# A change to a kernel

A Trainium2 kernel in raw Bass. Each change is traced through the code before it is run; then its result is given, and at the end why.

## The inputs

From the reference program:

~~~python
kernel_name = 'mk_adj_resnorm_d2_adj_r2_a21315'
_drawn_inputs = setup_inputs
def setup_inputs(seed: int=0):
    np.random.seed(seed)
    _w = jnp.asarray
    def _rec_inputs():
        import jax
        import jax.numpy as jnp
        _gk = jax.random.key(seed)
        x = -0.000929 + 1 * jax.random.normal(jax.random.fold_in(_gk, 1), (4096, 128), jnp.float32)
        _a = jax.random.bernoulli(jax.random.fold_in(_gk, 2), 0.000976562, (4096, 4096))
        _af = _a.astype(jnp.float32)
        adj = _af
        return (x, adj)
    x, adj = _rec_inputs()
    def _L0_gnn_setup():
        import jax, jax.numpy as jnp
        import numpy as np
        N, D = (4096, 128)
        EDGE_PROB = 0.005
        COS_EPS = 1e-08
        key = jax.random.key(seed)
        kx, ka = jax.random.split(key)
        x = jax.random.normal(kx, (N, D), dtype=jnp.float32)
        adj = (jax.random.uniform(ka, (N, N)) < EDGE_PROB).astype(jnp.float32)
        return {'t': jnp.float32(0.0), 'x': x, 'adj': adj, 'alpha': jnp.float32(0.5), 'beta': jnp.float32(1.0)}
    _L0_gnn_all = _L0_gnn_setup()
    _L0_gnn_in = {k: v for k, v in _L0_gnn_all.items() if k in ('t', 'alpha', 'beta')}
    del _L0_gnn_all
    def _L1_gnn_setup():
        import jax, jax.numpy as jnp
        import numpy as np
        N = 8192
        IN_DIM = 128
        OUT_DIM = 128
        key = jax.random.key(seed)
        k1, k2, k3 = jax.random.split(key, 3)
        X = jax.random.normal(k1, (N, IN_DIM), dtype=jnp.float32)
        adjm = jax.random.uniform(k2, (N, N), dtype=jnp.float32)
        stdv = float(np.sqrt(2.0 / (IN_DIM + OUT_DIM)))
        weights = jax.random.uniform(k3, (IN_DIM, OUT_DIM), dtype=jnp.float32, minval=-stdv, maxval=stdv)
        return {'X': X, 'adjm': adjm, 'weights': weights}
    _L1_gnn_all = _L1_gnn_setup()
    _L1_gnn_in = {k: v for k, v in _L1_gnn_all.items() if k in ('weights',)}
    del _L1_gnn_all
    return {'x': x, 'adj': adj, 'L0_gnn_t': _L0_gnn_in['t'], 'L0_gnn_alpha': _L0_gnn_in['alpha'], 'L0_gnn_beta': _L0_gnn_in['beta'], 'L1_gnn_weights': _L1_gnn_in['weights']}
def setup_inputs(seed=0):
    import zlib
    import numpy as np
    out = dict(_drawn_inputs(seed))
    spreads = {}
    factors = {}
    for name, (base, spread) in spreads.items():
        noise = np.random.default_rng([zlib.crc32(name.encode()), seed]).standard_normal(out[name].shape)
        drawn = base * np.exp(spread * noise) if base else spread * noise
        out[name] = jnp.asarray(drawn.astype(out[name].dtype))
    for name, factor in factors.items():
        out[name] = (out[name] * factor).astype(out[name].dtype)
    return out
~~~

## The kernel

This version passes the check below. Parts that the changes do not touch are left out, as marked.

~~~python
from contextlib import ExitStack
import concourse.bass as bass
from concourse import mybir
ALU = mybir.AluOpType
ACT = mybir.ActivationFunctionType
AX = mybir.AxisListType
F32 = mybir.dt.float32
F16 = mybir.dt.float16
F8 = mybir.dt.float8e4
U8 = mybir.dt.uint8
U32 = mybir.dt.uint32
I32 = mybir.dt.int32
P = 128
K = 4
BANK = 512
BYTE_ONE = 64
BYTE_F8 = 2.0
XN_SCALE = 64.0
E_SCALE = 4096.0
X_SCALE = 4096.0
W_SCALE = 128.0
LN_EPS = 1e-5
MIN_NORM = 1e-8
LOWEST = -3.0e38
def two_layer_gnn(nc, x, adj, alpha, beta, weights, out):
    N, D = x.shape
    R = N // P
    B = R // K
    CH = 1024
    C = N // CH
    TC = CH // P
    H = N // BANK
    TH = BANK // P
    LAG = 3
    TB = 4
    EXP_ORDER = (2, 3, 0, 1)
    ATTEND_ORDER = (0, 4, 1, 5, 2, 6, 3, 7)
    X_ORDER = (0, 2, 1, 3)
    G = 4
    assert D == P and C == 4 and H == 8 and R == 32 and B == 8
    with ExitStack() as ctx:
        def sb(name, shape, dt):
            return ctx.enter_context(nc.sbuf_tensor(name, shape, dt))
        def psum(name, shape, dt):
            return ctx.enter_context(nc.psum_tensor(name, shape, dt))
        def sem(name):
            return ctx.enter_context(nc.semaphore(name))
        packT = sb("packT", [P, R, CH // K], U32)
        stage = sb("stage", [P, G, N // K], U32)
# ... lines 50 to 52 left out
        x_parts = sb("x_parts", [P, R, 2 * D], F16)
# ... lines 54 to 56 left out
        scores = sb("scores", [P, 2, N], F32)
        u = sb("u", [P, R, D], F32)
        eT_parts = sb("eT_parts", [P, TB, 2, BANK], F16)
        e_parts = sb("e_parts", [P, 2, 2, CH], F16)
        eTx = sb("eTx", [P, 2, 2, 2 * TC, P], F16)
        ident = sb("ident", [P, P], F32)
        col = sb("col", [P, 30], F32)
        packed = sb("packed", [P, 2, CH // K], U32)
        norm = sb("norm", [P, R], F32)
# ... lines 66 to 73 left out
        def c(n):
            return col[:, n:n + 1]
        alpha_c, beta_c, e_alpha, sigma, u_scale, abs_beta = (c(n) for n in range(6))
        neg_max = [c(6), c(29)]
        total, r_total, gain = (c(n) for n in range(7, 10))
# ... lines 79 to 87 left out
        ps_e = psum("ps_e", [P, 4, BANK], F32)
        ps_acc = psum("ps_acc", [P, BANK], F32)
        ps_at = psum("ps_at", [P, BANK], F32)
        x_loaded = [sem(f"x_loaded{q}") for q in range(C)]
# ... lines 92 to 107 left out
        sign_done = sem("sign_done")
# ... lines 109 to 120 left out
        u_init = sem("u_init")
        cast_done = sem("cast_done")
        pack_step = sem("pack_step")
        packed_done = sem("packed_done")
        adj_turned = sem("adj_turned")
# ... lines 126 to 130 left out
        e_turned = sem("e_turned")
        e_hi = sem("e_hi")
        e_lo = sem("e_lo")
        ex_hi = sem("ex_hi")
        ex_lo = sem("ex_lo")
        ex_turned = [sem(f"ex_turned{n}") for n in range(2)]
        attn_part = sem("attn_part")
        u_half = sem("u_half")
        attn_read = sem("attn_read")
        total_done = sem("total_done")
        deg_done = sem("deg_done")
        deg_root = sem("deg_root")
        dis_done = sem("dis_done")
# ... lines 144 to 176 left out
        attn_ps = [ps_acc[:, :], ps_e[:, 3, :]]
# ... lines 178 to 182 left out
        words = [adj_bytes[:, q, :].bitcast(U32).rearrange("p (i w) -> p i w", i=C) for q in range(2)]
        packed_f = [packed[:, q, :].bitcast(F32) for q in range(2)]
        stage8 = [stage[:, n, :].bitcast(F8).rearrange("p (b i k) -> p b i k", b=B, k=K) for n in range(G)]
        def score_bank(h, start):
            return ps_e[:, h - 2 if h < 4 else h - 4, :] if start and h % 4 >= 2 else ps_s[:, h % 2, :]
        block = ctx.enter_context(nc.Block())
        @block.sync
        def _(sp):
            sp.dma_start(x_b[:, 0:2, :], x_v[:, 0:2, :]).then_inc(x_loaded[0], 16)
            sp.dma_start(alpha_c, alpha.rearrange("(a o) -> a o", o=1).to_broadcast([P, 1])).then_inc(small_loaded, 16)
            sp.dma_start(beta_c, beta.rearrange("(a o) -> a o", o=1).to_broadcast([P, 1])).then_inc(small_loaded, 16)
            for q in range(1, C):
                sp.dma_start(x_b[:, 2 * q:2 * q + 2, :], x_v[:, 2 * q:2 * q + 2, :]).then_inc(x_loaded[q], 16)
            sp.dma_start(wts_early, weights).then_inc(w_loaded, 16)
            def land_piece(b, k, i):
                sp.dma_start(land[:, i, :], adj_v[b, k, :, i * CH:(i + 1) * CH]).then_inc(land_full[i], 16)
            def turn_ex(r, q, n):
                sp.wait_ge(ex_lo, 2 * r + (n + 1))
                sp.dma_start_transpose(eTx[:, q, n, :, :],
                                       e_parts[:, n, :, :].rearrange("p a j -> p (a j)")).wait_op(
                                           x_loaded[0], 16, "sem-ge").then_inc(ex_turned[n], 16)
            for i in range(C):
                land_piece(0, 0, i)
            for k in range(1, K):
                for i in range(C):
                    sp.wait_ge(cast_done, (k - 1) * C + i + 1)
                    land_piece(0, k, i)
                    if k == K - 1 and i == 1:
                        turn_ex(0, 0, 1)
                if k == K - 2:
                    turn_ex(0, 0, 0)
                if k == K - 1:
                    turn_ex(1, 1, 0)
            with sp.Fori(1, B) as b:
                for k in range(K):
                    r, q = b * K + (k - 3), (k + 1) % 2
                    for i in range(C):
                        sp.wait_ge(cast_done, b * (K * C) + ((k - 1) * C + i + 1))
                        land_piece(b, k, i)
                        if i == 1:
                            turn_ex(r, q, 1)
                    turn_ex(r + 1, 1 - q, 0)
            for r in (R - 3, R - 2, R - 1):
                turn_ex(r, r % 2, 1)
                if r < R - 1:
                    turn_ex(r + 1, (r + 1) % 2, 0)
            sp.wait_ge(e_turned, R * TB)
            sp.wait_ge(ex_lo, 2 * R)
            sp.dma_start(wts, weights).then_inc(w_loaded, 16)
            with sp.Fori(0, B - 1) as b:
                sp.wait_ge(out_done, b * K + K)
                sp.dma_start(out_v[b], u_b[:, b, :]).then_inc(out_stored, 16)
            for part, r in ((slice(0, 3 * D), R - 1), (slice(3 * D, 4 * D), R)):
                sp.wait_ge(out_done, r)
                sp.dma_start(out_v[B - 1, :, part], u_b[:, B - 1, part]).then_inc(out_stored, 16)
            sp.wait_ge(out_stored, 16 * (B + 1))
        @block.gpsimd
        def _(pool):
# ... lines 241 to 245 left out
            def unit_rows(q):
                pool.wait_ge(rnorm_done, q + 1)
                nc.gpsimd.tensor_tensor(
                    early[:, q * CH:(q + 1) * CH].rearrange("p (r d) -> p r d", d=D), x_keep[:, q * TC:(q + 1) * TC, :],
                    norm_r[:, q * TC:(q + 1) * TC].unsqueeze(2).to_broadcast([P, TC, D]),
                    ALU.mult).then_inc(xn_done[q], 1)
            def sign_block(r, q, first=False):
                if not first:
                    pool.wait_ge(s_done, r * H - H)
                nc.gpsimd.tensor_tensor(xn_signed[:, q, :, :], xn_parts[:, :, bass.ds(r * P, P)],
                                        sign_beta.unsqueeze(2).to_broadcast([P, 2, P]), ALU.mult).then_inc(signed, 1)
            def pack(r, q, first=False):
                pool.wait_ge(cast_done, r * C + C)
                if not first:
                    pool.wait_ge(adj_turned, r - 1)
                nc.gpsimd.tensor_tensor(packed[:, q, :], words[q][:, 0, :], words[q][:, 1, :],
                                        ALU.add).then_inc(pack_step, 1)
                pool.wait_ge(pack_step, 2 * r + 1)
                nc.gpsimd.tensor_tensor(packed[:, q, :], packed[:, q, :], words[q][:, 2, :],
                                        ALU.add).then_inc(pack_step, 1)
                pool.wait_ge(pack_step, 2 * r + 2)
                nc.gpsimd.tensor_tensor(packed[:, q, :], packed[:, q, :], words[q][:, 3, :],
                                        ALU.add).then_inc(packed_done, 1)
            def ex_high(r, q, n, first=False):
                pool.wait_ge(exp_done, r * C + (n + 1))
                if not first:
                    pool.wait_ge(ex_turned[n], r * 16)
                nc.gpsimd.tensor_scalar(e_parts[:, n, 0, :], scores[:, q, (n + 2) * CH:(n + 3) * CH], E_SCALE, 1.0,
                                        ALU.mult, ALU.mult).wait_op(sign_done, 1, "sem-ge").then_inc(ex_hi, 1)
            unit_rows(1)
            unit_rows(3)
            pool.wait_ge(sign_done, 1)
            pool.wait_ge(xnt_lo, 1)
            sign_block(0, 0, first=True)
            sign_block(1, 1, first=True)
            pool.wait_ge(scales_done, 1)
            for n, q in enumerate(X_ORDER):
                x_q, u_q = x_keep[:, q * TC:(q + 1) * TC, :], u[:, q * TC:(q + 1) * TC, :]
                x_both = x_parts[:, q * TC:(q + 1) * TC, :]
                nc.gpsimd.tensor_scalar(u_q, x_q, x_up, 1.0, ALU.mult, ALU.mult).then_inc(x_scaled, 1)
                nc.gpsimd.tensor_scalar(x_both[:, :, 0:D], x_q, x_up, 1.0, ALU.mult, ALU.mult).then_inc(x_hi, 1)
                pool.wait_ge(x_scaled, n + 1)
                pool.wait_ge(x_hi, n + 1)
                nc.gpsimd.tensor_tensor(x_both[:, :, D:2 * D], u_q, x_both[:, :, 0:D], ALU.subtract).then_inc(x_lo, 1)
                if n == 0:
                    pack(0, 0, first=True)
                    ex_high(0, 0, 0, first=True)
                    ex_high(0, 0, 1, first=True)
                if n == 2:
                    sign_block(2, 0)
            pack(1, 1, first=True)
            ex_high(1, 1, 0)
            ex_high(1, 1, 1)
            pool.wait_ge(sigma_done, 1)
            for n, q in enumerate(X_ORDER):
                pool.wait_ge(x_lo, n + 1)
                v = u[:, q * TC:(q + 1) * TC, :].rearrange("p r d -> p (r d)")
                nc.gpsimd.tensor_scalar(v, v, u_scale, 1.0, ALU.mult, ALU.mult).then_inc(u_init, 1)
            sign_block(3, 1)
            pack(2, 0)
            ex_high(2, 0, 0)
            ex_high(2, 0, 1)
            with pool.Fori(2, R - 3, 2) as r:
                sign_block(r + 2, 0)
                pack(r + 1, 1)
                ex_high(r + 1, 1, 0)
                ex_high(r + 1, 1, 1)
                sign_block(r + 3, 1)
                pack(r + 2, 0)
                ex_high(r + 2, 0, 0)
                ex_high(r + 2, 0, 1)
            pack(R - 1, 1)
            pool.wait_ge(dis_done, 1)
            for q in range(C):
                y_q = x_keep[:, q * TC:(q + 1) * TC, :]
                nc.gpsimd.tensor_tensor(y_q, y_q, norm_r[:, q * TC:(q + 1) * TC].unsqueeze(2).to_broadcast([P, TC, D]),
                                        ALU.mult).then_inc(y_done, 1)
                pool.wait_ge(y_done, q + 1)
                nc.gpsimd.tensor_scalar(y_parts[:, q * TC:(q + 1) * TC, 0, :], y_q, 1.0, 1.0,
                                        ALU.mult, ALU.mult).then_inc(y_hi, 1)
                if q < 2:
                    ex_high(R - 1, 1, q)
        @block.scalar
        def _(act):
            def squares(q):
                act.wait_ge(x_loaded[q], 16)
                nc.scalar.activation(early[:, q * CH:(q + 1) * CH],
                                     x_keep[:, q * TC:(q + 1) * TC, :].rearrange("p r d -> p (r d)"),
                                     ACT.Square).then_inc(squares_done, 1)
            def block_squares(q):
                act.wait_ge(x_loaded[q], 16)
                for r in range(q * TC, (q + 1) * TC):
                    ins = nc.scalar.activation(early[:, r * P:(r + 1) * P], x_keep[:, r, :], ACT.Square,
# ... lines 339 to 344 left out
            def cast(r, q, i, first=False):
                if not first:
                    act.wait_ge(packed_done, r - 1)
                act.wait_ge(land_full[i], r * 16 + 16)
                nc.scalar.activation(adj_bytes[:, q, i * CH:(i + 1) * CH], land[:, i, :], ACT.Copy,
                                     scale=float(BYTE_ONE >> i), accum_out=deg[:, i, bass.ds(r, 1)]).then_inc(cast_done, 1)
# ... lines 351 to 367 left out
            act.wait_ge(small_loaded, 32)
            nc.scalar.activation(e_alpha, alpha_c, ACT.Exp, scale=-1.0).then_inc(alpha_exp, 1)
            act.wait_ge(scales_done, 1)
            cast(1, 1, 1, first=True)
            def exps(r, q, i):
                if i == EXP_ORDER[0]:
                    act.wait_ge(max_done, r + 1)
                piece = scores[:, q, i * CH:(i + 1) * CH]
                nc.scalar.activation(piece, piece, ACT.Exp, bias=neg_max[q], scale=abs_beta,
                                     accum_out=csum[:, q, i:i + 1]).then_inc(exp_done, 1)
            def e_high(r, b, start=False):
                act.wait_ge(e_turned, r * TB + (b + 1))
                if not start:
                    act.wait_ge(attn_part, r * H + (ATTEND_ORDER.index(b) + 1 - H))
                nc.scalar.activation(eT_parts[:, b, 0, :], ps_e[:, b % 2, :], ACT.Copy,
                                     scale=E_SCALE).then_inc(e_hi, 1)
            def row(r, q, start=False):
                for h in range(H):
                    if h % 2 == 0:
                        e_high(r, h // 2, start)
                    if h < C:
                        cast(r + 2, q, h)
                    else:
                        exps(r + 1, 1 - q, EXP_ORDER[h - C])
            exps(0, 0, 2)
            cast(1, 1, 2, first=True)
            exps(0, 0, 3)
            exps(0, 0, 0)
            cast(1, 1, 3, first=True)
            exps(0, 0, 1)
            row(0, 0, start=True)
            row(1, 1)
            with act.Fori(2, R - 3, 2) as r:
                row(r, 0)
                row(r + 1, 1)
            e_high(R - 2, 0)
            act.wait_ge(deg_done, 1)
            nc.scalar.activation(dis[:, :], dis[:, :], ACT.Sqrt).then_inc(deg_root, 1)
            e_high(R - 2, 1)
            nc.scalar.activation(table_loads[1], eps_c, ACT.Exp)
            for h in range(C, H):
                if h % 2 == 0:
                    e_high(R - 2, h // 2)
                exps(R - 1, 1, EXP_ORDER[h - C])
            for b in range(TB):
                e_high(R - 1, b)
                if b == 0:
                    nc.scalar.activation(table_loads[2], eps_c, ACT.Sqrt)
            def root(r, q, base):
                act.wait_ge(var_done, r + (base + 1))
                nc.scalar.activation(std[:, q:q + 1], var[q], ACT.Sqrt, bias=eps_c).then_inc(std_done, 1)
            def turned_out(r, n):
                act.wait_ge(x1_done, r + 1)
                nc.scalar.activation(u[:, r, :], x1_now[:, n, :], ACT.Copy).then_inc(x1_kept, 1)
                act.wait_ge(x1_turned, r + 1)
                nc.scalar.activation(x1t[:, n % 2, :], ps_s[:, n % 2, 0:P], ACT.Copy).then_inc(x1t_done, 1)
            def xw_high(r, n):
                act.wait_ge(xw_done, r + 1)
# ... lines 426 to 442 left out
            def sum_high(r, n):
                act.wait_ge(rows_done, r + (R + 1))
                nc.scalar.activation(summed[:, n % 2, :], ps_e[:, n, 0:D], ACT.Copy, scale=w_down).then_inc(hi_scaled, 1)
# ... lines 446 to 455 left out
        def _(dve):
# ... lines 457 to 478 left out
            def unit_rows(q):
                dve.wait_ge(rnorm_done, q + 1)
                nc.vector.tensor_tensor(
                    early[:, q * CH:(q + 1) * CH].rearrange("p (r d) -> p r d", d=D), x_keep[:, q * TC:(q + 1) * TC, :],
                    norm_r[:, q * TC:(q + 1) * TC].unsqueeze(2).to_broadcast([P, TC, D]),
                    ALU.mult).then_inc(xn_done[q], 1)
# ... lines 485 to 519 left out
            def store_adj(r):
                dve.wait_ge(adj_turned, r + 1)
                nc.vector.tensor_copy(packT[:, r, :], ps_at[:, 0:CH // K].bitcast(U32)).then_inc(adj_stored, 1)
            def mask(r, q, h, start=False):
                dve.wait_ge(s_done, r * H + (h + 1))
                if not start and h < TB:
                    dve.wait_ge(e_turned, r * TB + (h + 1 - 2 * TB))
                if not start and h >= TB:
                    dve.wait_ge(ex_lo, 2 * r + (h // 2 - 1 - 4))
                dve.wait_ge(cast_done, r * C + (h // 2 + 1))
                o = h * BANK
                nc.vector.tensor_tensor_reduce(
                    scores[:, q, o:o + BANK].rearrange("p (k q) -> p k q", k=K),
                    score_bank(h, r == 0 if start else False).rearrange("p (k q) -> p k q", k=K),
                    adj_bytes[:, q, o:o + BANK].rearrange("p (q k) -> p k q", k=K),
                    1.0 / (XN_SCALE * XN_SCALE * (BYTE_ONE >> (h // 2))), LOWEST, ALU.mult, ALU.max, cmax[:, q, h:h + 1]
                ).wait_op(sign_done, 1, "sem-ge").then_inc(scores_done, 1)
            def row_max(r, q):
                dve.wait_ge(scores_done, r * H + H)
                nc.vector.tensor_reduce(top, cmax[:, q, :], AX.X, ALU.max, negate=True).then_inc(top_done, 1)
                dve.wait_ge(top_done, r + 1)
                nc.vector.tensor_scalar(neg_max[q], top, abs_beta, None, ALU.mult).then_inc(max_done, 1)
            def e_low(r, b):
                dve.wait_ge(e_hi, r * TB + (b + 1))
                nc.vector.scalar_tensor_tensor(eT_parts[:, b, 1, :], ps_e[:, b % 2, :], E_SCALE,
                                               eT_parts[:, b, 0, :], ALU.mult, ALU.subtract).then_inc(e_lo, 1)
            def ex_low(r, q, n):
                dve.wait_ge(ex_hi, 2 * r + (n + 1))
                nc.vector.scalar_tensor_tensor(e_parts[:, n, 1, :], scores[:, q, (n + 2) * CH:(n + 3) * CH], E_SCALE,
                                               e_parts[:, n, 0, :], ALU.mult, ALU.subtract).then_inc(ex_lo, 1)
            def attn_add(r, q):
                dve.wait_ge(attn_part, r * H + H)
                dve.wait_ge(total_done, 3 * r + 3)
                nc.vector.scalar_tensor_tensor(u[:, r, :], attn_ps[q][:, 0:D], gain, u[:, r, :],
                                               ALU.mult, ALU.add).then_inc(u_half, 1)
                dve.wait_ge(u_half, r + 1)
                nc.vector.scalar_tensor_tensor(u[:, r, :], attn_ps[q][:, D:2 * D], gain, u[:, r, :],
                                               ALU.mult, ALU.add).then_inc(attn_read, 1)
            def total_step(r, q, n, start=False):
                if n == 0:
                    dve.wait_ge(exp_done, r * C + C)
                    ins = nc.vector.tensor_reduce(total, csum[:, q, :], AX.X, ALU.add)
                elif n == 1:
                    dve.wait_ge(total_done, 3 * r + 1)
                    ins = nc.vector.reciprocal(r_total, total)
                else:
                    dve.wait_ge(total_done, 3 * r + 2)
                    if not start:
                        dve.wait_ge(attn_read, r)
                    ins = nc.vector.tensor_scalar(gain, r_total, attn_scale, None, ALU.mult)
                ins.then_inc(total_done, 1)
# ... lines 571 to 586 left out
            def stage_block(r, n, pieces=range(C)):
                for i in pieces:
                    nc.vector.tensor_scalar(stage[:, n, i * CH // K:(i + 1) * CH // K], packT[:, r, :], i,
                                            BYTE_ONE * 0x01010101, ALU.logical_shift_left,
                                            ALU.bitwise_and).then_inc(staged, 1)
            def degrees(n):
                if n < C - 1:
                    link(nc.vector.scalar_tensor_tensor(dis[:, :], deg[:, n + 1, :], float(2 << n),
                                                        dis[:, :] if n else deg[:, 0, :], ALU.mult, ALU.add))
                if n == C - 2:
                    nc.vector.tensor_scalar(dis[:, :], dis[:, :], 1.0 / BYTE_ONE, 1.0,
                                            ALU.mult, ALU.max).then_inc(deg_done, 1)
                if n == C - 1:
                    dve.wait_ge(deg_root, 1)
                    link(nc.vector.reciprocal(dis[:, :], dis[:, :]))
                    nc.vector.tensor_scalar(norm_r[:, :], dis[:, :], x_up, None, ALU.mult).then_inc(dis_done, 1)
                    nc.vector.tensor_scalar(dis_out[:, :], dis[:, :], dif_scale, None, ALU.mult).then_inc(dis_done, 1)
            def y_low(q):
                dve.wait_ge(y_hi, q + 1)
                nc.vector.tensor_tensor(y_parts[:, q * TC:(q + 1) * TC, 1, :], x_keep[:, q * TC:(q + 1) * TC, :],
                                        y_parts[:, q * TC:(q + 1) * TC, 0, :], ALU.subtract).then_inc(y_lo, 1)
            def row(r, q, start=False, second=False, last_two=False):
                for h in range(H):
                    if last_two and h == 0:
                        degrees(0)
                        degrees(1)
                        degrees(2)
                    if last_two and h == 2:
                        degrees(3)
                    if h < C:
                        mask(r + 1, 1 - q, h + C, start)
                    elif not last_two:
                        mask(r + 2, q, h - C)
                    if last_two and h in (4, 5):
                        stage_block(0, 0, ((0, 1), (2, 3))[h % 2])
                    if h % 2 == 0:
                        e_low(r, h // 2)
                    if h == 1:
                        ex_low(r, q, 1)
                    if h == 3:
                        row_max(r + 1, 1 - q)
                    if h == 5 and not start:
                        if second:
                            dve.wait_ge(u_init, C)
                        attn_add(r - 1, 1 - q)
                    if h == 6:
                        store_adj(r)
                    if last_two and h == 6:
                        y_low(0)
                    if h == 7:
                        ex_low(r + 1, 1 - q, 0)
                    if last_two and h == 7:
                        stage_block(1, 1, (0, 1))
                    if h in (3, 4, 6):
                        total_step(r, q, (3, 4, 6).index(h), start)
            row(0, 0, start=True)
            row(1, 1, second=True)
            with dve.Fori(2, R - 3, 2) as r:
                row(r, 0)
                row(r + 1, 1)
            dve.wait_ge(cast_done, C * R)
            row(R - 2, 0, last_two=True)
            dve.wait_ge(adj_stored, R - 1)
            for h in range(H):
                if h % 2 == 0:
                    e_low(R - 1, h // 2)
                if h == 1:
                    ex_low(R - 1, 1, 1)
                if h in (0, 2, 4):
                    y_low(h // 2 + 1)
                if h == 0:
                    stage_block(1, 1, (2, 3))
                if h == 5:
                    attn_add(R - 2, 0)
                    store_adj(R - 1)
                    stage_block(2, 2)
                if h in (3, 4, 6):
                    total_step(R - 1, 1, (3, 4, 6).index(h))
            stage_block(3, 3)
            attn_add(R - 1, 1)
            dve.wait_ge(dis_done, 2)
            dve.wait_ge(adj_stored, R)
            def spread(r, q, base):
                dve.wait_ge(relu_done if base else sums_read, r + 1)
                nc.vector.bn_stats(stats[:, :], u[:, r, :]).wait_op(sign_done, 1, "sem-ge").then_inc(bn_done, 1)
                dve.wait_ge(bn_done, r + (base + 1))
                nc.vector.bn_aggr(mv[:, q, :], stats[:, :]).wait_op(sign_done, 1, "sem-ge").then_inc(var_done, 1)
            def head0(r, n, first=False):
                ps = sum_ps[n] if first else ps_e[:, n, :]
                nc.vector.scalar_tensor_tensor(u[:, r, :], ps[:, 0:D], dis_out[:, bass.ds(r, 1)], u[:, r, :],
# ... lines 677 to 739 left out
        def _(pe):
            pe.wait_ge(ident_done, 1)
            def keep_busy(n):
                for _ in range(n):
                    nc.tensor.matmul(ps_acc[:, 0:P], ident[:, :], ident[:, :], start=True, stop=True)
# ... lines 745 to 763 left out
            def turn_adj(r, q, first=False):
                if first:
                    pe.wait_ge(scales_done, 1)
                else:
                    pe.wait_ge(adj_stored, r)
                pe.wait_ge(packed_done, r + 1)
                for n in range(CH // K // P):
                    ins = nc.tensor.transpose(ps_at[:, n * P:(n + 1) * P], packed_f[q][:, n * P:(n + 1) * P],
                                              ident[:, :])
                ins.then_inc(adj_turned, 1)
            def cosines(r, q, h, start=False):
# ... lines 775 to 783 left out
                for part, other in ((0, 0), (0, 1), (1, 0)):
                    ins = nc.tensor.matmul(score_bank(h, start), xn_signed[:, q, part, :], xn_parts[:, other, o:o + BANK],
                                           start=(part == 0 and other == 0), stop=(part == 1))
                ins.then_inc(s_done, 1)
            def turn_e(r, q, b, start=False):
                if b % 2 == 0:
                    pe.wait_ge(exp_done, r * C + (EXP_ORDER.index(b // 2) + 1))
                if not (start and b < 2):
                    pe.wait_ge(e_lo, r * TB + (b - 1))
                for n in range(TH):
                    t = TH * b + n
                    ins = nc.tensor.transpose(ps_e[:, b % 2, n * P:(n + 1) * P], scores[:, q, t * P:(t + 1) * P],
                                              ident[:, :])
                ins.then_inc(e_turned, 1)
            def attend(r, q, k, start=False, early=False):
                b = ATTEND_ORDER[k]
                if b < TB:
                    pe.wait_ge(e_lo, r * TB + (b + 1))
                else:
                    pe.wait_ge(ex_turned[b // 2 - 2], r * 16 + 16)
                if k == 0 and not early:
                    pe.wait_ge(attn_read, r - 1)
                if start:
                    pe.wait_ge(x_lo, X_ORDER.index(b // 2) + 1)
                for n in range(TH):
                    t = TH * b + n
                    if b < TB:
                        hi, lo = (eT_parts[:, b, a, n * P:(n + 1) * P] for a in range(2))
                    else:
                        hi, lo = (eTx[:, q, b // 2 - 2, a * TC + t % TC, :] for a in range(2))
                    nc.tensor.matmul(attn_ps[q][:, 0:2 * D], hi, x_parts[:, t, :],
                                     start=(k == 0 and n == 0), stop=(k == H - 1 and n == TH - 1),
                                     skip_group_check=True)
                    ins = nc.tensor.matmul(attn_ps[q][:, 0:D], lo, x_parts[:, t, 0:D],
                                           start=False, stop=(k == H - 1 and n == TH - 1), skip_group_check=True)
                ins.then_inc(attn_part, 1)
            y_tiles = [y_parts[:, t, :, :] for t in range(R)]
            xw_tiles = [x_parts[:, t, :] for t in range(R)]
            def sums(r, i):
# ... lines 823 to 829 left out
                if i == C - 1:
                    ins.then_inc(rows_done, 1)
            def row(r, q, start=False, left=2, second=False):
                for h in range(H):
                    if h % 2 == 0:
                        turn_e(r, q, h // 2, start)
                    if h == 1:
                        turn_adj(r, q, start)
                    if h < C and left >= 1:
                        cosines(r + 1, 1 - q, h + C)
                    elif h >= C and left >= 2:
                        cosines(r + 2, q, h - C)
                    if h >= LAG:
                        attend(r, q, h - LAG, start, start or second)
                    elif not start:
                        attend(r - 1, 1 - q, h + H - LAG, second)
                    if left == 0 and h >= 1:
                        sums((h - 1) % 2, (h - 1) // 2)
# ... lines 848 to 920 left out
_INS = ["x", "adj", "L0_gnn_alpha", "L0_gnn_beta", "L1_gnn_weights"]
def kernel(**inputs):
# ... lines 923 to 928 left out
    for name in _INS:
        a = _np.ascontiguousarray(inputs[name])
        arrays[f"in_{name}"] = a
        args.append(nc.dram_tensor(f"in_{name}", a.shape, _mybir.dt.from_np(a.dtype), kind="ExternalInput").ap())
    res = nc.dram_tensor("out_0", (4096, 128), _mybir.dt.float32, kind="ExternalOutput").ap()
# ... lines 934 to 937 left out
~~~

## The check

Each version is built for the chip and then run in the instruction-level simulator with its race detector on. The run must end, and the outputs must be finite and agree with the reference within bounds. A version can fail by a data race, a semaphore race, a deadlock, NaN or inf, wrong values, a read of memory that it has not written, or a refusal by the build. The simulator fills memory that was never written with NaN and refuses most reads of bytes that still belong to an earlier tile.

## Change 1, to the kernel above

~~~diff
--- before.py
+++ after.py
@@ -32,10 +32,14 @@
     H = N // BANK
     TH = BANK // P
     LAG = 3
-    TB = 4
-    EXP_ORDER = (2, 3, 0, 1)
-    ATTEND_ORDER = (0, 4, 1, 5, 2, 6, 3, 7)
-    X_ORDER = (0, 2, 1, 3)
+    TB = 3
+    EXP_ORDER = (2, 3, 1, 0)
+    TURN_ORDER = (2, 0, 1)
+    ATTEND_ORDER = (2, 4, 5, 0, 6, 1, 7, 3)
+    X_ORDER = (1, 2, 0, 3)
+    DMA_BANKS = ((4, 5), (6, 7), (3,))
+    DMA_PIECE = {4: 0, 5: 0, 6: 1, 7: 1, 3: 2}
+    X = len(DMA_BANKS)
     G = 4
     assert D == P and C == 4 and H == 8 and R == 32 and B == 8
     with ExitStack() as ctx:
@@ -57,8 +61,9 @@
         scores = sb("scores", [P, 2, N], F32)
         u = sb("u", [P, R, D], F32)
         eT_parts = sb("eT_parts", [P, TB, 2, BANK], F16)
-        e_parts = sb("e_parts", [P, 2, 2, CH], F16)
+        e_parts = sb("e_parts", [P, 5, 2, BANK], F16)
         eTx = sb("eTx", [P, 2, 2, 2 * TC, P], F16)
+        attn_sb = sb("attn_sb", [P, 2 * D], F32)
         ident = sb("ident", [P, P], F32)
         col = sb("col", [P, 30], F32)
         packed = sb("packed", [P, 2, CH // K], U32)
@@ -133,10 +138,11 @@
         e_lo = sem("e_lo")
         ex_hi = sem("ex_hi")
         ex_lo = sem("ex_lo")
-        ex_turned = [sem(f"ex_turned{n}") for n in range(2)]
+        ex_turned = [sem(f"ex_turned{n}") for n in range(X)]
         attn_part = sem("attn_part")
-        u_half = sem("u_half")
         attn_read = sem("attn_read")
+        attn_half = sem("attn_half")
+        attn_added = sem("attn_added")
         total_done = sem("total_done")
         deg_done = sem("deg_done")
         deg_root = sem("deg_root")
@@ -183,6 +189,14 @@
         words = [adj_bytes[:, q, :].bitcast(U32).rearrange("p (i w) -> p i w", i=C) for q in range(2)]
         packed_f = [packed[:, q, :].bitcast(F32) for q in range(2)]
         stage8 = [stage[:, n, :].bitcast(F8).rearrange("p (b i k) -> p b i k", b=B, k=K) for n in range(G)]
+        ex_tiles = [[eTx[:, q, 0, :, :], eTx[:, q, 1, :, :],
+                     stage[:, G - 1, q * (BANK // 1):(q + 1) * (BANK // 1)].bitcast(F16).rearrange(
+                         "p (t i) -> p t i", i=P)] for q in range(2)]
+        ex_parts = [e_parts[:, 0:2, :, :].rearrange("p n a j -> p (n a j)").rearrange("p (a j) -> p a j", a=2),
+                    e_parts[:, 2:4, :, :].rearrange("p n a j -> p (n a j)").rearrange("p (a j) -> p a j", a=2),
+                    e_parts[:, 4, :, :]]
+        def ex_from(q, n):
+            return scores[:, q, DMA_BANKS[n][0] * BANK:(DMA_BANKS[n][-1] + 1) * BANK]
         def score_bank(h, start):
             return ps_e[:, h - 2 if h < 4 else h - 4, :] if start and h % 4 >= 2 else ps_s[:, h % 2, :]
         block = ctx.enter_context(nc.Block())
@@ -197,18 +211,17 @@
             def land_piece(b, k, i):
                 sp.dma_start(land[:, i, :], adj_v[b, k, :, i * CH:(i + 1) * CH]).then_inc(land_full[i], 16)
             def turn_ex(r, q, n):
-                sp.wait_ge(ex_lo, 2 * r + (n + 1))
-                sp.dma_start_transpose(eTx[:, q, n, :, :],
-                                       e_parts[:, n, :, :].rearrange("p a j -> p (a j)")).wait_op(
-                                           x_loaded[0], 16, "sem-ge").then_inc(ex_turned[n], 16)
+                sp.wait_ge(ex_lo, X * r + (n + 1))
+                sp.dma_start_transpose(ex_tiles[q][n], ex_parts[n].rearrange("p a j -> p (a j)")).wait_op(
+                    x_loaded[0], 16, "sem-ge").then_inc(ex_turned[n], 16)
             for i in range(C):
                 land_piece(0, 0, i)
             for k in range(1, K):
                 for i in range(C):
                     sp.wait_ge(cast_done, (k - 1) * C + i + 1)
                     land_piece(0, k, i)
-                    if k == K - 1 and i == 1:
-                        turn_ex(0, 0, 1)
+                    if k == K - 1 and i in (1, 2):
+                        turn_ex(0, 0, i)
                 if k == K - 2:
                     turn_ex(0, 0, 0)
                 if k == K - 1:
@@ -219,15 +232,16 @@
                     for i in range(C):
                         sp.wait_ge(cast_done, b * (K * C) + ((k - 1) * C + i + 1))
                         land_piece(b, k, i)
-                        if i == 1:
-                            turn_ex(r, q, 1)
+                        if i in (1, 2):
+                            turn_ex(r, q, i)
                     turn_ex(r + 1, 1 - q, 0)
             for r in (R - 3, R - 2, R - 1):
                 turn_ex(r, r % 2, 1)
+                turn_ex(r, r % 2, 2)
                 if r < R - 1:
                     turn_ex(r + 1, (r + 1) % 2, 0)
             sp.wait_ge(e_turned, R * TB)
-            sp.wait_ge(ex_lo, 2 * R)
+            sp.wait_ge(ex_lo, X * R)
             sp.dma_start(wts, weights).then_inc(w_loaded, 16)
             with sp.Fori(0, B - 1) as b:
                 sp.wait_ge(out_done, b * K + K)
@@ -270,8 +284,15 @@
                 pool.wait_ge(exp_done, r * C + (n + 1))
                 if not first:
                     pool.wait_ge(ex_turned[n], r * 16)
-                nc.gpsimd.tensor_scalar(e_parts[:, n, 0, :], scores[:, q, (n + 2) * CH:(n + 3) * CH], E_SCALE, 1.0,
+                nc.gpsimd.tensor_scalar(ex_parts[n][:, 0, :], ex_from(q, n), E_SCALE, 1.0,
                                         ALU.mult, ALU.mult).wait_op(sign_done, 1, "sem-ge").then_inc(ex_hi, 1)
+            def attn_add(r):
+                pool.wait_ge(attn_read, r + 1)
+                nc.gpsimd.tensor_tensor(u[:, bass.ds(r, 1), :], u[:, bass.ds(r, 1), :], attn_sb[:, 0:D].unsqueeze(1),
+                                        ALU.add).wait_op(sign_done, 1, "sem-ge").then_inc(attn_half, 1)
+                pool.wait_ge(attn_half, r + 1)
+                nc.gpsimd.tensor_tensor(u[:, bass.ds(r, 1), :], u[:, bass.ds(r, 1), :], attn_sb[:, D:2 * D].unsqueeze(1),
+                                        ALU.add).wait_op(sign_done, 1, "sem-ge").then_inc(attn_added, 1)
             unit_rows(1)
             unit_rows(3)
             pool.wait_ge(sign_done, 1)
@@ -291,29 +312,39 @@
                     pack(0, 0, first=True)
                     ex_high(0, 0, 0, first=True)
                     ex_high(0, 0, 1, first=True)
+                    ex_high(0, 0, 2, first=True)
                 if n == 2:
                     sign_block(2, 0)
             pack(1, 1, first=True)
             ex_high(1, 1, 0)
             ex_high(1, 1, 1)
+            ex_high(1, 1, 2)
             pool.wait_ge(sigma_done, 1)
             for n, q in enumerate(X_ORDER):
                 pool.wait_ge(x_lo, n + 1)
                 v = u[:, q * TC:(q + 1) * TC, :].rearrange("p r d -> p (r d)")
                 nc.gpsimd.tensor_scalar(v, v, u_scale, 1.0, ALU.mult, ALU.mult).then_inc(u_init, 1)
+            pool.wait_ge(u_init, C)
             sign_block(3, 1)
             pack(2, 0)
+            attn_add(0)
             ex_high(2, 0, 0)
             ex_high(2, 0, 1)
+            ex_high(2, 0, 2)
             with pool.Fori(2, R - 3, 2) as r:
                 sign_block(r + 2, 0)
                 pack(r + 1, 1)
+                attn_add(r - 1)
                 ex_high(r + 1, 1, 0)
                 ex_high(r + 1, 1, 1)
+                ex_high(r + 1, 1, 2)
                 sign_block(r + 3, 1)
                 pack(r + 2, 0)
+                attn_add(r)
                 ex_high(r + 2, 0, 0)
                 ex_high(r + 2, 0, 1)
+                ex_high(r + 2, 0, 2)
+            attn_add(R - 3)
             pack(R - 1, 1)
             pool.wait_ge(dis_done, 1)
             for q in range(C):
@@ -323,8 +354,10 @@
                 pool.wait_ge(y_done, q + 1)
                 nc.gpsimd.tensor_scalar(y_parts[:, q * TC:(q + 1) * TC, 0, :], y_q, 1.0, 1.0,
                                         ALU.mult, ALU.mult).then_inc(y_hi, 1)
-                if q < 2:
+                if q < X:
                     ex_high(R - 1, 1, q)
+            attn_add(R - 2)
+            attn_add(R - 1)
         @block.scalar
         def _(act):
             def squares(q):
@@ -375,28 +408,37 @@
                 piece = scores[:, q, i * CH:(i + 1) * CH]
                 nc.scalar.activation(piece, piece, ACT.Exp, bias=neg_max[q], scale=abs_beta,
                                      accum_out=csum[:, q, i:i + 1]).then_inc(exp_done, 1)
-            def e_high(r, b, start=False):
-                act.wait_ge(e_turned, r * TB + (b + 1))
+            def e_high(r, n, start=False):
+                act.wait_ge(e_turned, r * TB + (n + 1))
                 if not start:
-                    act.wait_ge(attn_part, r * H + (ATTEND_ORDER.index(b) + 1 - H))
-                nc.scalar.activation(eT_parts[:, b, 0, :], ps_e[:, b % 2, :], ACT.Copy,
+                    act.wait_ge(attn_part, r * H + (ATTEND_ORDER.index(TURN_ORDER[n]) + 1 - H))
+                nc.scalar.activation(eT_parts[:, n, 0, :], ps_e[:, n, :], ACT.Copy,
                                      scale=E_SCALE).then_inc(e_hi, 1)
-            def row(r, q, start=False):
+            def attn_out(r, q, first=False):
+                act.wait_ge(attn_part, r * H + H)
+                act.wait_ge(total_done, 3 * r + 3)
+                if not first:
+                    act.wait_ge(attn_added, r)
+                nc.scalar.activation(attn_sb[:, :], attn_ps[q][:, 0:2 * D], ACT.Copy,
+                                     scale=gain).then_inc(attn_read, 1)
+            def row(r, q, start=False, second=False):
                 for h in range(H):
-                    if h % 2 == 0:
+                    if h in (0, 2, 4):
                         e_high(r, h // 2, start)
                     if h < C:
                         cast(r + 2, q, h)
                     else:
                         exps(r + 1, 1 - q, EXP_ORDER[h - C])
+                    if h == C - 1 and not start:
+                        attn_out(r - 1, 1 - q, second)
             exps(0, 0, 2)
             cast(1, 1, 2, first=True)
             exps(0, 0, 3)
+            exps(0, 0, 1)
+            cast(1, 1, 3, first=True)
             exps(0, 0, 0)
-            cast(1, 1, 3, first=True)
-            exps(0, 0, 1)
             row(0, 0, start=True)
-            row(1, 1)
+            row(1, 1, second=True)
             with act.Fori(2, R - 3, 2) as r:
                 row(r, 0)
                 row(r + 1, 1)
@@ -405,14 +447,17 @@
             nc.scalar.activation(dis[:, :], dis[:, :], ACT.Sqrt).then_inc(deg_root, 1)
             e_high(R - 2, 1)
             nc.scalar.activation(table_loads[1], eps_c, ACT.Exp)
+            attn_out(R - 3, 1)
             for h in range(C, H):
-                if h % 2 == 0:
-                    e_high(R - 2, h // 2)
+                if h == C:
+                    e_high(R - 2, 2)
                 exps(R - 1, 1, EXP_ORDER[h - C])
             for b in range(TB):
                 e_high(R - 1, b)
                 if b == 0:
                     nc.scalar.activation(table_loads[2], eps_c, ACT.Sqrt)
+            attn_out(R - 2, 0)
+            attn_out(R - 1, 1)
             def root(r, q, base):
                 act.wait_ge(var_done, r + (base + 1))
                 nc.scalar.activation(std[:, q:q + 1], var[q], ACT.Sqrt, bias=eps_c).then_inc(std_done, 1)
@@ -522,10 +567,10 @@
                 nc.vector.tensor_copy(packT[:, r, :], ps_at[:, 0:CH // K].bitcast(U32)).then_inc(adj_stored, 1)
             def mask(r, q, h, start=False):
                 dve.wait_ge(s_done, r * H + (h + 1))
-                if not start and h < TB:
-                    dve.wait_ge(e_turned, r * TB + (h + 1 - 2 * TB))
-                if not start and h >= TB:
-                    dve.wait_ge(ex_lo, 2 * r + (h // 2 - 1 - 4))
+                if not start and h in TURN_ORDER:
+                    dve.wait_ge(e_turned, r * TB + (TURN_ORDER.index(h) + 1 - 2 * TB))
+                if not start and h in DMA_PIECE:
+                    dve.wait_ge(ex_lo, r * X + (DMA_PIECE[h] + 1 - 2 * X))
                 dve.wait_ge(cast_done, r * C + (h // 2 + 1))
                 o = h * BANK
                 nc.vector.tensor_tensor_reduce(
@@ -539,22 +584,14 @@
                 nc.vector.tensor_reduce(top, cmax[:, q, :], AX.X, ALU.max, negate=True).then_inc(top_done, 1)
                 dve.wait_ge(top_done, r + 1)
                 nc.vector.tensor_scalar(neg_max[q], top, abs_beta, None, ALU.mult).then_inc(max_done, 1)
-            def e_low(r, b):
-                dve.wait_ge(e_hi, r * TB + (b + 1))
-                nc.vector.scalar_tensor_tensor(eT_parts[:, b, 1, :], ps_e[:, b % 2, :], E_SCALE,
-                                               eT_parts[:, b, 0, :], ALU.mult, ALU.subtract).then_inc(e_lo, 1)
+            def e_low(r, n):
+                dve.wait_ge(e_hi, r * TB + (n + 1))
+                nc.vector.scalar_tensor_tensor(eT_parts[:, n, 1, :], ps_e[:, n, :], E_SCALE,
+                                               eT_parts[:, n, 0, :], ALU.mult, ALU.subtract).then_inc(e_lo, 1)
             def ex_low(r, q, n):
-                dve.wait_ge(ex_hi, 2 * r + (n + 1))
-                nc.vector.scalar_tensor_tensor(e_parts[:, n, 1, :], scores[:, q, (n + 2) * CH:(n + 3) * CH], E_SCALE,
-                                               e_parts[:, n, 0, :], ALU.mult, ALU.subtract).then_inc(ex_lo, 1)
-            def attn_add(r, q):
-                dve.wait_ge(attn_part, r * H + H)
-                dve.wait_ge(total_done, 3 * r + 3)
-                nc.vector.scalar_tensor_tensor(u[:, r, :], attn_ps[q][:, 0:D], gain, u[:, r, :],
-                                               ALU.mult, ALU.add).then_inc(u_half, 1)
-                dve.wait_ge(u_half, r + 1)
-                nc.vector.scalar_tensor_tensor(u[:, r, :], attn_ps[q][:, D:2 * D], gain, u[:, r, :],
-                                               ALU.mult, ALU.add).then_inc(attn_read, 1)
+                dve.wait_ge(ex_hi, X * r + (n + 1))
+                nc.vector.scalar_tensor_tensor(ex_parts[n][:, 1, :], ex_from(q, n), E_SCALE,
+                                               ex_parts[n][:, 0, :], ALU.mult, ALU.subtract).then_inc(ex_lo, 1)
             def total_step(r, q, n, start=False):
                 if n == 0:
                     dve.wait_ge(exp_done, r * C + C)
@@ -605,7 +642,7 @@
                 dve.wait_ge(y_hi, q + 1)
                 nc.vector.tensor_tensor(y_parts[:, q * TC:(q + 1) * TC, 1, :], x_keep[:, q * TC:(q + 1) * TC, :],
                                         y_parts[:, q * TC:(q + 1) * TC, 0, :], ALU.subtract).then_inc(y_lo, 1)
-            def row(r, q, start=False, second=False, last_two=False):
+            def row(r, q, start=False, last_two=False):
                 for h in range(H):
                     if last_two and h == 0:
                         degrees(0)
@@ -619,16 +656,12 @@
                         mask(r + 2, q, h - C)
                     if last_two and h in (4, 5):
                         stage_block(0, 0, ((0, 1), (2, 3))[h % 2])
-                    if h % 2 == 0:
+                    if h in (0, 2, 4):
                         e_low(r, h // 2)
-                    if h == 1:
-                        ex_low(r, q, 1)
+                    if h in (1, 3):
+                        ex_low(r, q, (h + 1) // 2)
                     if h == 3:
                         row_max(r + 1, 1 - q)
-                    if h == 5 and not start:
-                        if second:
-                            dve.wait_ge(u_init, C)
-                        attn_add(r - 1, 1 - q)
                     if h == 6:
                         store_adj(r)
                     if last_two and h == 6:
@@ -640,7 +673,7 @@
                     if h in (3, 4, 6):
                         total_step(r, q, (3, 4, 6).index(h), start)
             row(0, 0, start=True)
-            row(1, 1, second=True)
+            row(1, 1)
             with dve.Fori(2, R - 3, 2) as r:
                 row(r, 0)
                 row(r + 1, 1)
@@ -648,22 +681,21 @@
             row(R - 2, 0, last_two=True)
             dve.wait_ge(adj_stored, R - 1)
             for h in range(H):
-                if h % 2 == 0:
+                if h in (0, 2, 4):
                     e_low(R - 1, h // 2)
-                if h == 1:
-                    ex_low(R - 1, 1, 1)
+                if h in (1, 3):
+                    ex_low(R - 1, 1, (h + 1) // 2)
                 if h in (0, 2, 4):
                     y_low(h // 2 + 1)
                 if h == 0:
                     stage_block(1, 1, (2, 3))
                 if h == 5:
-                    attn_add(R - 2, 0)
                     store_adj(R - 1)
                     stage_block(2, 2)
                 if h in (3, 4, 6):
                     total_step(R - 1, 1, (3, 4, 6).index(h))
+            dve.wait_ge(attn_added, R)
             stage_block(3, 3)
-            attn_add(R - 1, 1)
             dve.wait_ge(dis_done, 2)
             dve.wait_ge(adj_stored, R)
             def spread(r, q, base):
@@ -785,37 +817,38 @@
                     ins = nc.tensor.matmul(score_bank(h, start), xn_signed[:, q, part, :], xn_parts[:, other, o:o + BANK],
                                            start=(part == 0 and other == 0), stop=(part == 1))
                 ins.then_inc(s_done, 1)
-            def turn_e(r, q, b, start=False):
-                if b % 2 == 0:
+            def turn_e(r, q, n, start=False):
+                b = TURN_ORDER[n]
+                if n < 2:
                     pe.wait_ge(exp_done, r * C + (EXP_ORDER.index(b // 2) + 1))
-                if not (start and b < 2):
-                    pe.wait_ge(e_lo, r * TB + (b - 1))
-                for n in range(TH):
-                    t = TH * b + n
-                    ins = nc.tensor.transpose(ps_e[:, b % 2, n * P:(n + 1) * P], scores[:, q, t * P:(t + 1) * P],
+                if not start:
+                    pe.wait_ge(e_lo, r * TB + (n + 1 - TB))
+                for i in range(TH):
+                    t = TH * b + i
+                    ins = nc.tensor.transpose(ps_e[:, n, i * P:(i + 1) * P], scores[:, q, t * P:(t + 1) * P],
                                               ident[:, :])
                 ins.then_inc(e_turned, 1)
             def attend(r, q, k, start=False, early=False):
                 b = ATTEND_ORDER[k]
-                if b < TB:
-                    pe.wait_ge(e_lo, r * TB + (b + 1))
+                if b in TURN_ORDER:
+                    pe.wait_ge(e_lo, r * TB + (TURN_ORDER.index(b) + 1))
+                    hi, lo = (eT_parts[:, TURN_ORDER.index(b), a, :].rearrange("p (t i) -> p t i", i=P) for a in range(2))
                 else:
-                    pe.wait_ge(ex_turned[b // 2 - 2], r * 16 + 16)
+                    n = DMA_PIECE[b]
+                    pe.wait_ge(ex_turned[n], r * 16 + 16)
+                    width = TH * len(DMA_BANKS[n])
+                    hi, lo = (ex_tiles[q][n][:, a * width + TH * DMA_BANKS[n].index(b):, :] for a in range(2))
                 if k == 0 and not early:
                     pe.wait_ge(attn_read, r - 1)
                 if start:
                     pe.wait_ge(x_lo, X_ORDER.index(b // 2) + 1)
-                for n in range(TH):
-                    t = TH * b + n
-                    if b < TB:
-                        hi, lo = (eT_parts[:, b, a, n * P:(n + 1) * P] for a in range(2))
-                    else:
-                        hi, lo = (eTx[:, q, b // 2 - 2, a * TC + t % TC, :] for a in range(2))
-                    nc.tensor.matmul(attn_ps[q][:, 0:2 * D], hi, x_parts[:, t, :],
-                                     start=(k == 0 and n == 0), stop=(k == H - 1 and n == TH - 1),
+                for i in range(TH):
+                    t = TH * b + i
+                    nc.tensor.matmul(attn_ps[q][:, 0:2 * D], hi[:, i, :], x_parts[:, t, :],
+                                     start=(k == 0 and i == 0), stop=(k == H - 1 and i == TH - 1),
                                      skip_group_check=True)
-                    ins = nc.tensor.matmul(attn_ps[q][:, 0:D], lo, x_parts[:, t, 0:D],
-                                           start=False, stop=(k == H - 1 and n == TH - 1), skip_group_check=True)
+                    ins = nc.tensor.matmul(attn_ps[q][:, 0:D], lo[:, i, :], x_parts[:, t, 0:D],
+                                           start=False, stop=(k == H - 1 and i == TH - 1), skip_group_check=True)
                 ins.then_inc(attn_part, 1)
             y_tiles = [y_parts[:, t, :, :] for t in range(R)]
             xw_tiles = [x_parts[:, t, :] for t in range(R)]
@@ -831,7 +864,7 @@
                     ins.then_inc(rows_done, 1)
             def row(r, q, start=False, left=2, second=False):
                 for h in range(H):
-                    if h % 2 == 0:
+                    if h in (0, 2, 4):
                         turn_e(r, q, h // 2, start)
                     if h == 1:
                         turn_adj(r, q, start)
~~~

### Trace

1. The diff in order.
- Constants: `TB` 4→3, new `EXP_ORDER`, `TURN_ORDER`, `ATTEND_ORDER`, `X_ORDER`, `DMA_BANKS`, `DMA_PIECE`, X=3.
- Tiles: `eT_parts` has 3 slots, `e_parts` becomes [P,5,2,512], `attn_sb` is new.
- Semaphores: three `ex_turned`; `attn_half` and `attn_added` replace `u_half`.
- Views: `ex_tiles` (piece 2 inside `stage[:, 3]`), `ex_parts`, `ex_from`.
- SP: a third `turn_ex` per row, counts in X.
- Pool: `ex_high` for three pieces, `attn_add` moved here.
- ACT: `e_high` over n and banks `ps_e[:, 0..2]`, new `attn_out`, exps reordered.
- DVE: mask waits, `e_low`, `ex_low`, `attn_add` removed, `attn_added` wait before `stage_block(3, 3)`.
- PE: `turn_e` into three banks, `attend` in the new order.

2. Sizes and shapes. `eT_parts` goes from 8192 to 6144 bytes, `e_parts` from 8192 to 10240, `attn_sb` adds 1024: +1024 net. Several tiles are left out, so the total cannot be formed. `stage[:, 3, q*512:(q+1)*512]` is 2048 bytes, 1024 fp16 or 8 tiles of 128; `ex_parts[2]` gives 2·512 = 1024 columns. For pieces 0 and 1 the width is 8 tiles, hi at 0..7 and lo at 8..15 of `eTx[:, q, n]`. For bank 3 the width is 4, lo at tile 4. All agree.

3. Does each reader wait for the right exp? Exps run 2,3,1,0. Pieces 0, 1, 2 of `ex_high` cover banks 4-5, 6-7, 3, and wait for 4r+1, 4r+2, 4r+3: chunks 2, 3, 1. `turn_e` n=0 (bank 2) waits for 4r+3, n=1 (bank 0) for 4r+4; n=2 (bank 1) follows on the same queue. Correct.

4. `turn_e(0,0,2,start=True)` writes `ps_e[:, 2]` with no `e_lo` wait, where `score_bank(6, True)` put row 0's scores. Can the mask still be reading? PE has passed exp_done 4; exps of row 0 wait for `max_done` 1, and `row_max` waits for `scores_done` 8. That chain closes it. Bank 3 belongs to `attn_ps[1]`, and row 1 reaches it later still. In steady state `e_lo >= 3r+n-2` means the same bank of row r-1 was drained by ACT and DVE.

5. Score reuse at row r+2. `mask(r+2, h)` for h=2,0,1 waits for e_turned 3r+1, 3r+2, 3r+3. Banks 4,5 wait for ex_lo 3r+1, 6,7 for 3r+2, 3 for 3r+3. Row 2 gives exactly 1..3 each. All eight banks are in one of the two tables. DVE meets mask(r+2,1) at h=5; PE turns that bank at h=4, needing only e_lo 3r. No cycle.

6. `eT_parts[:, n]` reuse. `e_high(r,n)` waits for attn_part 8r-7, 8r-4, 8r-2, matching indices 0, 3, 5 of banks 2, 0, 1 in `ATTEND_ORDER`. `e_low` follows `e_hi`, so the lo half is covered.

7. Can DMA of row r overwrite `ex_tiles[q][n]` while row r-2 attends? `turn_ex` waits for ex_lo 3r+n+1, hence ex_hi, hence an exp of row r. On ACT those exps (row r-1, h=4 on) come after `attn_out(r-2)`, which waits for attn_part 8(r-1), all of row r-2. Source reuse is held by `pool.wait_ge(ex_turned[n], r * 16)`. The Trainium skill says only a DMA's full 16 means landed; each `ex_turned[n]` has one transfer in flight, since the next needs the previous through Pool. All transposes issue from SP, a single stream.

8. The new `attn_sb` path. ACT writes both halves after attn_part 8r+8 and total_done 3r+3. Pool adds after attn_read r+1; its second add waits for `attn_half`. ACT overwrites only after `attn_added >= r`, with only row 0 exempt through `second=True`. `gain` is rewritten after attn_read r. Row r's first attend waits for attn_read r-1, so row r-2's accumulator was read. GpSimd may not touch PSUM; it now reads only SBUF. `u` starts through `pool.wait_ge(u_init, C)`. Legal and ordered.

9. Trips of Pool's `attn_add`: 0 before the loop; r=2 gives 1, 2; a middle r=14 gives 13, 14; the last, r=28, gives 27, 28; then 29, 30, 31. Thirty-two in order, matching `attn_added, R`.

10. Does `attn_add` before `ex_high` deadlock Pool? In row r ACT does `attn_out(r-1)` at h=3, before exps(r+1), which `ex_high(r+1)` needs anyway. `attn_out(r-1)` needs PE's attend k=7 at h=2 of row r: bank 3 through `ex_turned[2]`, from `ex_low(r-1,·,2)` in DVE's previous row. SP issues that transpose after cast (r+1, 2), made in ACT's row r-1. `pack(r+1)` stands ahead of `attn_add(r-1)`, so PE's `turn_adj` is not starved. Total step 3r comes from DVE's row r-1. No cycle.

11. Prologue. SP needs cast_done 8 before `turn_ex(0,0,0)`, then 10 and 11 before pieces 1, 2. Casts of row 2 lie in ACT row 0; `ex_low(0,·,2)` is DVE row 0 h=3. `ex_high(1,1,2)` then gets `ex_turned[2]` 16. The first attend, bank 2, waits for x_lo 1, and `X_ORDER` starts with 1; chunks 2, 0, 3 wait for 2, 3, 4. The prologue `ex_low(0,0,0)` is left out.

12. Tail. `attn_out(29)` precedes exps(31), and Pool's `attn_add(29)` precedes `pack(31)`. `ex_high(31,·,2)` wants exp_done 127 and ex_turned[2] 496, from SP's row 30 transpose; neither depends on the y pieces after it. DVE's total step for row 31 wants attn_read 31: `attn_out(30)` follows the three `e_high(31)`, needing PE's h=4 turn with e_lo 93. Reached.

13. Is `stage[3]` rewritten too soon? `dve.wait_ge(attn_added, R)` precedes `stage_block(3, 3)` and implies attn_part 256, so piece 2 is read. The earlier staging writes slots 0..2. That wait also orders the later printed DVE accesses to `u` behind Pool. Could PE need slot 3 before finishing the attends? The bodies of `sums` and the PE tail are left out; in row 31 the printed calls name only blocks 0 and 1.

14. Remaining dark spots: aliases in left-out lines (`early`, `wts_early`, `sum_ps`) might touch `stage[3]`, `ps_e[:, 2]` or a fourth `eT_parts` slot. Nothing printed shows it.

15. Weighing: every printed hazard closes. The riskiest new access is the DMA transpose into `stage[:, 3]`, closed by `attn_out`'s `act.wait_ge(attn_part, r * H + H)` between rows and by `dve.wait_ge(attn_added, R)` at the end. The forecast is a pass, with residual risk in unprinted aliases and SBUF space.

Verdict before the run: it passes the check (chance of passing: 77 in 100).

### Result

The version passed the check. It also gave the right result on a Trainium2 chip.

## Why change 1 passed

A near version failed with a data race:

~~~text
RaceCondition: Single-core race (core 0)
READ(packed) without proper synchronization with prior op WRITE(packed) which is Pool instruction #308, but this READ is only synchronized with Pool instructions through #306.
Prior Instruction I-583 :  PL TensorTensor wait:S[adj_turned]>=30 out=[dt.uint32@packed_set+256:[[512, 128], [1, 256]]] in=[dt.uint32@adj_bytes_set+1024:[[2048, 128], [1, 256]], dt.uint32@adj_bytes_set+1280:[[2048, 128], [1, 256]]] op=AluOpType.add  update:S[pack_step]++1
[cut]
~~~

From that version to this one:

~~~diff
--- before.py
+++ after.py
@@ -290,8 +290,8 @@
                 pool.wait_ge(attn_read, r + 1)
                 nc.gpsimd.tensor_tensor(u[:, bass.ds(r, 1), :], u[:, bass.ds(r, 1), :], attn_sb[:, 0:D].unsqueeze(1),
-                                        ALU.add).then_inc(attn_half, 1)
+                                        ALU.add).wait_op(sign_done, 1, "sem-ge").then_inc(attn_half, 1)
                 pool.wait_ge(attn_half, r + 1)
                 nc.gpsimd.tensor_tensor(u[:, bass.ds(r, 1), :], u[:, bass.ds(r, 1), :], attn_sb[:, D:2 * D].unsqueeze(1),
-                                        ALU.add).then_inc(attn_added, 1)
+                                        ALU.add).wait_op(sign_done, 1, "sem-ge").then_inc(attn_added, 1)
             unit_rows(1)
             unit_rows(3)
@@ -345,5 +345,4 @@
                 ex_high(r + 2, 0, 1)
                 ex_high(r + 2, 0, 2)
-            pack(R - 1, 1)
             attn_add(R - 3)
             pack(R - 1, 1)
~~~

The tail of Pool is the delicate place: `attn_add(R - 3)` is inserted beside `pack(R - 1, 1)`, and every pack wait is a fixed count. Here row 31 is packed once. Its adds follow `pool.wait_ge(adj_turned, r - 1)`, which is 30, so row 29's use of `packed[:, 1]` is over. The later adds wait for `pack_step` 63 and 64, and PE waits for `packed_done` 32.

The near version calls `pack(R - 1, 1)` on both sides of `attn_add(R - 3)`. The message's write waits for `adj_turned` >= 30, reads `adj_bytes` at +1024 and +1280, and writes `packed` at +256: the first add of a row-31 pack. In the repeat, `pack_step` 63 and 64 were already met by the first call, so its adds no longer wait for each other. The reader is cut off. It is likely the repeat's second add: "through #306" fits the wait on `attn_half` if only compute instructions are counted. PE's transpose of row 31 would also be exposed, since the first call already raised `packed_done` to 32. The rule comes from the code, with the message as witness: a count met by an earlier increment orders nothing later. The Trainium skill's GPSIMD page warns that consecutive Pool instructions are no barrier when one core reads partitions that another core wrote; these adds cover the same partitions throughout, so the case here rests on the missing wait that the race detector reports. The `sign_done` waits added to `attn_add` do not touch `packed`.

The other new sharing, piece 2 in `stage[:, 3]`, is kept by `dve.wait_ge(attn_added, R)` before `stage_block(3, 3)`.

The trace in hindsight. The forecast was right. Steps 7, 8 and 13 decided it: reuse of the transposed pieces, the `attn_sb` handshake with its 32 `attn_add` calls (step 9), and the late rewrite of `stage[:, 3]`. Recounted: `attn_part` 8r-7, 8r-4, 8r-2; `ex_turned` 496; `exp_done` 127; `e_lo` 93; net growth 1024 bytes. Steps 9 and 12 follow the `attn_add` calls and place `attn_add(29)` before `pack(31)`, but no step counts the packs, which is what the near version got wrong. Steps 13 and 14 left the `sums` body and aliases open, and step 2 the space total; the build, the simulator and the correct chip result settle these for this version.

To carry over. When a call is inserted beside a helper whose waits are fixed counts computed from the row number, count how often that helper runs for each row: a repeated call finds its counts already met, so its steps and its consumers lose their order.
